# A change to a kernel

A Trainium2 kernel in raw Bass. Each change is traced through the code before it is run; then its result is given, and at the end why.

## The inputs

From the reference program:

~~~python
kernel_name = 'mk_decoder_preln_d1_seqx_r4_754e92'
~~~

The reference program's inputs, by name, type and shape:

~~~text
x: float32 [8, 512, 256]
ctx_1024: float32 [8, 64, 256]
L0_attn_qkv_w: float32 [768, 256]
L0_attn_qkv_b: float32 [768]
L0_attn_proj_w: float32 [256, 256]
L0_attn_proj_b: float32 [256]
L0_ffn_w_router: float32 [8, 256]
L0_ffn_w1_stack: float32 [8, 256, 256]
L0_ffn_w2_stack: float32 [8, 256, 256]
L0_ffn_ws1: float32 [512, 256]
L0_ffn_ws2: float32 [256, 512]
~~~

## The kernel

This version passes the check below. Parts that the changes do not touch are left out, as marked.

~~~python
from contextlib import ExitStack
import concourse.bass as bass
from concourse import mybir
F32 = mybir.dt.float32
BF16 = mybir.dt.bfloat16
F32R = mybir.dt.float32r
I32 = mybir.dt.int32
ALU = mybir.AluOpType
ACT = mybir.ActivationFunctionType
AX = mybir.AxisListType
B, S, D = 8, 512, 256
H, HD = 16, 16
P = 128
TB = S // P
KD = D // P
GH = 4
NG = H // GH
SLOTS = NG * TB
AHEAD = 7
PARTS_Q = (0, 0, 0, 1, 1, 2)
PARTS_K = (0, 1, 2, 0, 1, 0)
NS = len(PARTS_Q)
KS_ROWS = NS * HD
KM_ROWS = KS_ROWS + 2
SC = 64
E, F = 8, 256
FS = 512
NFS = FS // P
# ... lines 29 to 34 stand in the diff
C_FIRST = TB * E
C_STEPS = C_FIRST + E
C_UPTO = C_STEPS + B * TB
NCONST = C_UPTO + E * E
def decoder_layer(nc, x, ctx_n, ctx_t, wqk_t, bqk, wv_t, bv, wp_t, bp, wr_t, w1_t, w2_t, ws1_t,
                  ws2_t, ident_d, tri_d, const_d, table_d, out):
    scratch = nc.dram_tensor("qk_parts", [2, 3, 4, P, S], BF16).ap()
    x_rows = nc.dram_tensor("x_rows", [E * ROOM, D], F32).ap()
    y_rows = nc.dram_tensor("y_rows", [TILES * P, D], F32).ap()
    x_turned = nc.dram_tensor("x_turned", [B, P, KD, S], F32).ap()
    with ExitStack() as stack:
        def sem(name):
            return stack.enter_context(nc.semaphore(name))
        bank = [stack.enter_context(nc.psum_tensor(f"bank{i}", [P, 512], F32)) for i in range(8)]
        mid, end = bank[3], bank[7]
        NSB = 3
        def sb(name, shape, dt=F32):
            return stack.enter_context(nc.sbuf_tensor(name, shape, dt))
        xs = sb("xs", [P, B * TB, D])
        ident = sb("ident", [P, P])
        tri = sb("tri", [P, 2, P], BF16)
        const = sb("const", [P, NCONST])
        rank = const[:, 0:TB * E].rearrange("p (t e) -> p t e", e=E)
        first = const[:, C_FIRST:C_FIRST + E]
        steps = const[:, C_STEPS:C_STEPS + B * TB]
        upto = const[:, C_UPTO:C_UPTO + E * E].rearrange("p (a b) -> p a b", b=E)
        chosen = sb("chosen", [P, 2, B * TB, E])
        place = sb("place", [P, 2, B * TB])
        weight = sb("weight", [P, 2, B * TB])
        next_row = sb("next_row", [P, E])
        minus_half = sb("minus_half", [P, TB])
        px = sb("px", [P, TB, SC])
        xm = sb("xm", [P, TB])
        xb = sb("xb", [P, TB])
        xsum = sb("xsum", [P, TB])
        xr = sb("xr", [P, TB])
        rt = {n: sb("rt_" + n, [P, TB, E]) for n in
              ("d", "e", "eq1", "s1", "oh1", "e2", "eq2", "s2", "oh2", "row", "p1", "p2")}
        rc = {n: sb("rc_" + n, [P, TB]) for n in ("m", "m1", "sm1", "m2", "sm2", "den", "r")}
        oh = sb("oh", [P, TB, E], BF16)
        rows_i = sb("rows_i", [P, 2, TB], I32)
        zero_i = sb("zero_i", [1, E], I32)
        zeros = sb("zeros", [P, D])
        st = [sb(f"st{i}", [P, TB, 6]) for i in range(2)]
        mv = [sb(f"mv{i}", [P, TB, 2]) for i in range(2)]
        var = [sb(f"var{i}", [P, TB]) for i in range(2)]
        rstd = [sb(f"rstd{i}", [P, TB]) for i in range(2)]
        expert_i = sb("expert_i", [1, TILES], I32)
        row_i = sb("row_i", [1, TILES], I32)
        result_i = sb("result_i", [P, 2, B * TB], I32)
        result_now = sb("result_now", [P, 2, TB], I32)
        tiles = sb("tiles", [P, E])
        incl = sb("incl", [P, E])
        excl = sb("excl", [P, E])
        shift = sb("shift", [P, E])
        counted = sb("counted", [P, E])
        with ExitStack() as phase:
            def sb1(name, shape, dt=F32):
# ... lines 93 to 137 left out
        tab_t = sb("tab_t", [1, TILES])
        tab_a = sb("tab_a", [1, TILES, E])
        tab_b = sb("tab_b", [1, TILES, E])
        tab_c = sb("tab_c", [1, 2, TILES])
        tab_0 = sb("tab_0", [1, TILES])
# ... lines 143 to 219 left out
        def _(sp):
# ... lines 221 to 281 left out
                if prv2:
                    turned_store(b - 2)
                if prv:
                    context_load(b - 1)
                max_rows(b, par, 2)
                max_rows(b, par, 3)
                if nxt2:
                    for c in range(3):
                        scratch_out(b + 2, par, c)
                if nxt:
                    max_rows(b + 1, 1 - par, 0)
                if nxt2:
                    scratch_out(b + 2, par, 3)
            sp.wait_ge(tri_set, 1)
            for i in range(2):
                sp.dma_start(KS[i][KS_ROWS:KM_ROWS], tri[:, 1, :]).then_inc(ones_in, 16)
            for c in range(4):
                scratch_out(0, 0, c)
            stack_load(0, 0)
            for c in range(4):
                scratch_out(1, 1, c)
            max_rows(0, 0, 0)
            batch(0, 0)
            batch(1, 1)
            with sp.Fori(0, 2) as i:
                for u in range(2):
                    batch(2 * i + 2 + u, u)
            sp.wait_ge(q3_done, 4 * B)
            sp.dma_start(wsraw[:, 0, :], ws1_t.rearrange("p k f -> p (k f)")).then_inc(ws_in, 16)
            sp.dma_start(wsraw[:, 1, :], ws2_t.rearrange("p k f -> p (k f)")).then_inc(ws_in, 16)
            batch(6, 0)
            sp.wait_ge(s_ready, 64 * 7)
            sp.dma_start(w1raw[:], w1_t).then_inc(w1_in, 16)
            sp.dma_start(w2raw[:], w2_t).then_inc(w2_in, 16)
            batch(7, 1)
            sp.wait_ge(vmm_done, 2 * B)
            sp.wait_ge(scr_out, 64 * B)
            sp.dma_start(tab_0[:], table_d).then_inc(table_in, 16)
            turned_store(B - 2)
            context_load(B - 1)
            turned_store(B - 1)
            sp.wait_ge(zero_done, 1)
            apart(sp)
            for e in range(E):
                row = sp.value_load(zero_i[0:1, e:e + 1], min_val=0, max_val=E * ROOM - P)
                sp.dma_start(x_rows[bass.ds(row, P), :], zeros[:]).then_inc(zero_out, 16)
            def tile_load(t, i, u):
                if not (isinstance(t, int) and t < RING):
                    sp.wait_ge(tx_done, t - RING + 1)
                    apart(sp)
                row = sp.value_load(row_i[0:1, bass.ds(t, 1)], min_val=0,
                                    max_val=E * ROOM - P)
                sp.dma_start(xt[:, u, :], x_rows[bass.ds(row, P), :]).then_inc(xt_in[u], 16)
            def tile_store(t, i, u):
                sp.wait_ge(yt_done, t + 1)
                apart(sp)
                sp.dma_start(y_rows[bass.ds(P * t, P), :], yt[:, u, :]).then_inc(yt_out[u], 16)
            sp.wait_ge(table_done, 1)
# ... lines 340 to 351 stand in the diff
                sp.dma_start(out[bass.ds(b, 1)].rearrange("o (t p) d -> p (o t) d", p=P),
                             tile(b, 0, TB)).then_inc(out_done, 16)
            def half_load(b, h):
                if not (isinstance(b, int) and b == 0):
                    sp.wait_ge(xsl_done, 2 * b + h - 1)
                    apart(sp)
                src = x_turned[bass.ds(b, 1)].rearrange("o p k s -> p (o k) s")
                sp.dma_start(xs3[:, h], src[:, :, h * HB:(h + 1) * HB]).then_inc(xs3_in[h], 16)
            for h in range(2):
                half_load(0, h)
            with sp.Fori(0, B - 1) as b:
                for h in range(2):
                    half_load(b + 1, h)
                block_out(b)
            block_out(B - 1)
            sp.wait_ge(out_done, 16 * B)
        @block.tensor
        def _(pe):
            def misc_free(prev):
                if prev:
                    pe.wait_ge(prev[0], prev[1])
            def transposes(a, k, prev):
                pe.wait_ge(norm_done, TB * (a + 1))
                misc_free(prev)
                for t in range(TB):
                    mm = pe.transpose(mid[:, t * P:(t + 1) * P], xn[0][:, t, k * P:(k + 1) * P],
                                      ident[:])
                mm.then_inc(tr_done, 1)
                return xnT_done, KD * a + k + 1
            def project_qk(a, c, prev):
                pe.wait_ge(xnT_done, KD * (a + 1))
                misc_free(prev)
                for k in range(KD):
                    mm = pe.matmul(mid[:], wqk[:, k, c * P:(c + 1) * P], xnT[0][:, k, :],
                                   start=(k == 0), stop=(k == KD - 1))
                mm.then_inc(qkmm_done, 1)
                return qk_done, 4 * a + c + 1
            def project_v(a, i, prev):
                misc_free(prev)
                for t in range(2):
                    for k in range(KD):
                        mm = pe.matmul(mid[:, t * D:(t + 1) * D],
                                       xnT[0][:, k, (2 * i + t) * P:(2 * i + t + 1) * P],
                                       wv[:, k, :], start=(k == 0), stop=(k == KD - 1))
                mm.then_inc(vmm_done, 1)
                return v_done, 4 * a + 2 * i + 2
            def max_scores(a, par, m):
                if m == 0:
                    pe.wait_ge(stack_in, 16 * 2 * NS * (a + 1))
                for q in range(TB):
                    n = 4 * m + q
                    if not (isinstance(a, int) and a == 0 and n < 2):
                        pe.wait_ge(max_done, 64 * a + n - 1)
                    pe.matmul(bank[4 + n % 2][:], QS[par][0:KS_ROWS, m, q * P:(q + 1) * P],
                              KS[par][0:KS_ROWS, m, :], start=True, stop=True
                              ).then_inc(mx_ready, 1)
                    yield
            def turn_max(a, g, prev):
                pe.wait_ge(max_done, 64 * a + 16 * (g + 1))
                misc_free(prev)
                pe.transpose(end[0:GH * TB, 0:P], mneg[:, g % 2, :], ident[:]
                             ).then_inc(tm_done, 1)
                return m2_done, NG * a + g + 1
            def turn_sums(b, g, prev):
                pe.wait_ge(o_done, NG * b + g + 1)
                misc_free(prev)
                for t in range(TB):
                    mm = pe.transpose(end[:, t * P:(t + 1) * P], o_sb[:, t * P:(t + 1) * P],
                                      ident[:])
                mm.then_inc(turn_done, 1)
                return on_done, NG * b + g + 1
            def turn_heads(b, k, prev):
                pe.wait_ge(on_done, NG * (b + 1))
                misc_free(prev)
                for t in range(TB):
# ... lines 427 to 520 left out
            def batch(b, par):
# ... lines 522 to 526 left out
                for s in range(SLOTS):
# ... lines 528 to 533 left out
                    elif nxt:
                        ahead = max_scores(b + 1, 1 - par, m - SLOTS)
                    for j in range(GH):
                        scores(b, par, s, j)
                        next(ahead, None)
                        if j == 1:
                            if s > 0:
                                values(b, par, s - 1)
                            elif prv:
# ... lines 543 to 562 left out
                    if s % 4 == 1:
# ... lines 564 to 566 left out
                        elif nxt:
                            in_end = turn_max(b + 1, 0, in_end)
                    if s % 4 == 2:
                        if s > 2:
                            in_end = turn_sums(b, s // 4 - 1, in_end)
                        elif prv:
# ... lines 573 to 600 left out
            with pe.Fori(0, 2) as i:
# ... lines 602 to 662 left out
                    mm = pe.transpose(bank[4 + u % 2][:, k * P:(k + 1) * P],
                                      sq_t[:, u % 2, k * P:(k + 1) * P], ident[:])
                mm.then_inc(th_done, 1)
            def tile_down(t, u):
                pe.wait_ge(htl_done, t + 1)
                if not (isinstance(t, int) and t < 2):
                    pe.wait_ge(yt_done, t - 1)
                e = tile_expert(u)
                three_passes(bank[6 + u % 2][:, 0:D], [
                    ([hT2[i][:, u % 2, k, :] for i in range(2)],
                     [w2[i][:, bass.ds(e, 1), k, :] for i in range(2)]) for k in range(F // P)
                ]).then_inc(l2_done, 1)
            def tile_step(s, i, u):
                if not (isinstance(s, int) and s + 1 >= TILES):
                    tile_turn(s + 1, i + (u == RING - 1), (u + 1) % RING)
                if not (isinstance(s, int) and s >= TILES):
                    tile_up(s, u)
                if not (isinstance(s, int) and not 1 <= s <= TILES):
                    tile_turn_hidden(s - 1, u + RING - 1)
                if not (isinstance(s, int) and s < 2):
                    tile_down(s - 2, u + RING - 2)
                    if not (isinstance(s, int) and s + RING - 2 >= TILES):
                        load_expert(s + RING - 2, u + RING - 2)
            pe.wait_ge(table_done, 1)
            tile_turn(0, 0, 0)
            for t in range(RING):
                load_expert(t, t)
            pe.wait_ge(w1_hi, 4)
            pe.wait_ge(w1_lo, 4)
            pe.wait_ge(w2_hi, 4)
            pe.wait_ge(w2_lo, 4)
            for s in range(RING):
                tile_step(s, 0, s)
            with pe.Fori(1, TILES // RING - 1) as i:
                for u in range(RING):
                    tile_step(RING * i + u, i, u)
            for s in range(TILES - RING, TILES + 2):
                tile_step(s, s // RING, s % RING)
            def shared_up(b, h):
                pe.wait_ge(xsl_done, 2 * b + h + 1)
                for c in range(NFS):
                    if not (isinstance(b, int) and b == 0 and h == 0):
                        pe.wait_ge(relus_done, NFS * (2 * b + h - 1) + c + 1)
                    three_passes(bank[c][:, 0:HB], [
                        ([ws1[i][:, k, c * P:(c + 1) * P] for i in range(2)],
                         [xs2[i][:, h, k, :] for i in range(2)]) for k in range(KD)
                    ]).then_inc(up_done, 1)
            def shared_down(b, h):
                pe.wait_ge(hsl_done, NFS * (2 * b + h + 1))
                if not (isinstance(b, int) and b == 0):
                    pe.wait_ge(shared_done, 2 * b + h - 1)
                for t in range(2):
                    mm = three_passes(bank[4 + h][:, t * D:(t + 1) * D], [
                        ([hs[i][:, h, c, t * P:(t + 1) * P] for i in range(2)],
                         [ws2[i][:, c, :] for i in range(2)]) for c in range(NFS)])
                mm.then_inc(down_done, 1)
            pe.wait_ge(ws_hi, 2)
# ... lines 720 to 737 stand in the diff
                act.wait_ge(tr_done, KD * a + k + 1)
                if not (isinstance(a, int) and a == 0):
                    act.wait_ge(vmm_done, 2 * a)
                act.activation(xnT[0][:, k, :], mid[:], ACT.Copy).then_inc(xnT_done, 1)
            def copy_qk(a, c):
                act.wait_ge(qkmm_done, 4 * a + c + 1)
                if not (isinstance(a, int) and a == 0 and c < 2):
                    act.wait_ge(r1_done, 4 * a + c - 1)
                act.activation(qk[:, c % 2, :], mid[:], ACT.Identity, bias=bqks[:, c:c + 1]
                               ).then_inc(qk_done, 1)
            def second_part(a, c):
                act.wait_ge(r1_done, 4 * a + c + 1)
                if not (isinstance(a, int) and a == 0):
                    act.wait_ge(scr_out, 64 * a)
                act.activation(parts[:, 1, c, :], rest[:, c % 2, :], ACT.Copy).then_inc(q2_done, 1)
            def copy_o(b, g):
                act.wait_ge(pv_done, SLOTS * b + TB * (g + 1))
                if not (isinstance(b, int) and b == 0 and g == 0):
                    act.wait_ge(turn_done, NG * b + g)
                act.activation(o_sb[:], bank[6][:], ACT.Copy).then_inc(o_done, 1)
            def copy_oT(b, k):
                act.wait_ge(ont_done, KD * b + k + 1)
                if not (isinstance(b, int) and b == 0):
                    act.wait_ge(pj_done, 2 * b)
                act.activation(oT[:, k, :], end[:], ACT.Copy).then_inc(oT_done, 1)
            def copy_front(a, r, k):
                act.wait_ge(f_tr, KD * (2 * a + r) + k + 1)
                if r == 0:
                    if not (isinstance(a, int) and a == 0):
                        act.wait_ge(lg_done, a)
                    dst = xnT[1]
                else:
                    if not (isinstance(a, int) and a == 0):
                        act.wait_ge(rt_mm, a)
                        act.wait_ge(turned_out, 16 * a)
                    dst = xrT
                act.activation(dst[:, k, :], (end, mid)[r][:], ACT.Copy).then_inc(f_T, 1)
            def context_probs(a):
                act.wait_ge(xm_done, 2 * a + 2)
                if not (isinstance(a, int) and a == 0):
                    act.wait_ge(pt_done, a)
                    act.wait_ge(xr_done, a)
                for t in range(TB):
                    act.activation(px[:, t, :], mid[:, t * SC:(t + 1) * SC], ACT.Exp,
                                   bias=xb[:, t:t + 1], scale=D ** -0.5,
                                   accum_out=xsum[:, t:t + 1]).then_inc(px_done, 1)
            def copy_probs(a):
                act.wait_ge(pt_done, a + 1)
                if not (isinstance(a, int) and a == 0):
                    act.wait_ge(xpv_done, 2 * a)
                act.activation(pT[0:SC, :], mid[0:SC, :], ACT.Copy).then_inc(pT_done, 1)
            def router_exp(a):
                act.wait_ge(rt_d, a + 1)
                if not (isinstance(a, int) and a == 0):
                    act.wait_ge(rt_step, ROUTE_STEPS * a)
                act.activation(rt["e"][:], rt["d"][:], ACT.Exp).then_inc(rt_e, 1)
            def batch(b, par):
                prv2, prv, nxt, nxt2 = flags(b)
                for s in range(SLOTS):
# ... lines 797 to 813 left out
                    if s % 4 == 0:
                        if s > 0:
                            copy_o(b, s // 4 - 1)
                        elif prv:
# ... lines 818 to 837 left out
            with act.Fori(0, 2) as i:
# ... lines 839 to 888 left out
                if not (isinstance(t, int) and t < RING):
                    act.wait_ge(yt_out[u % RING], 16 * i)
                act.activation(yt[:, u % RING, :], bank[6 + u % 2][:, 0:D], ACT.Copy
                               ).then_inc(yt_done, 1)
            def tile_step(s, i, u):
                if not (isinstance(s, int) and s + 1 >= TILES):
                    tile_hi(s + 1, u + 1)
                if not (isinstance(s, int) and s >= TILES):
                    tile_relu(s, u)
                if not (isinstance(s, int) and not 1 <= s <= TILES):
                    tile_hidden_hi(s - 1, u + 1)
                if not (isinstance(s, int) and s < 2):
                    tile_result(s - 2, i - (u < 2), (u + RING - 2) % RING)
            act.wait_ge(rows_out, 16 * 2 * TB * B)
            act.wait_ge(turned_out, 16 * B)
            tile_hi(0, 0)
            for s in range(2 * RING):
                tile_step(s, s // RING, s % RING)
            with act.Fori(2, TILES // RING - 1) as i:
                for u in range(RING):
                    tile_step(RING * i + u, i, u)
            for s in range(TILES - RING, TILES + 2):
                tile_step(s, s // RING, s % RING)
            def shared_hi(b, h):
                act.wait_ge(xs3_in[h], 16 * (b + 1))
                if not (isinstance(b, int) and b == 0):
                    act.wait_ge(up_done, NFS * (2 * b + h - 1))
                act.activation(xs2[0][:, h].rearrange("p k s -> p (k s)"),
                               xs3[:, h].rearrange("p k s -> p (k s)"), ACT.Copy
                               ).then_inc(xsh_done, 1)
            def shared_relu(b, h):
                n = NFS * (2 * b + h)
                for c in range(NFS):
                    act.wait_ge(up_done, n + c + 1)
                    if not (isinstance(b, int) and b == 0 and h == 0):
                        act.wait_ge(sqs_done, n - NFS + c + 1)
                    act.activation(relu_s[:, c, :], bank[c][:, 0:HB], ACT.Relu
                                   ).then_inc(relus_done, 1)
            def shared_square(b, h):
                n = NFS * (2 * b + h)
                for c in range(NFS):
                    act.wait_ge(relus_done, n + c + 1)
                    if not (isinstance(b, int) and b == 0 and h == 0):
                        act.wait_ge(hsl_done, n - NFS + c + 1)
                    act.activation(sq_s[:, c, :], relu_s[:, c, :], ACT.Square
                                   ).then_inc(sqs_done, 1)
            def shared_hidden_hi(b, h):
                n = NFS * (2 * b + h)
                if not (isinstance(b, int) and b == 0):
                    act.wait_ge(down_done, 2 * b + h - 1)
                for c in range(NFS):
                    act.wait_ge(sqs_done, n + c + 1)
                    act.activation(hs[0][:, h, c, :], sq_s[:, c, :], ACT.Copy
                                   ).then_inc(hsh_done, 1)
            act.wait_ge(w2_lo, 4)
            act.wait_ge(ws_in, 32)
            act.activation(ws1[0][:].rearrange("p k f -> p (k f)"), wsraw[:, 0, :], ACT.Copy
# ... lines 946 to 971 stand in the diff
                if first:
                    dve.wait_ge(x_in[a], 16)
                if not (isinstance(a, int) and a == 0):
                    dve.wait_ge(mv_done, TB * a)
                apart(dve)
                for t in range(TB):
                    dve.bn_stats(st[0][:, t, :], tile(a, t)[:, 0]).then_inc(bn_done, 1)
                    yield
                if not (isinstance(a, int) and a == 0):
                    dve.wait_ge(norm_done, TB * a)
                dve.wait_ge(bn_done, TB * (a + 1))
                apart(dve)
                for t in range(TB):
                    dve.bn_aggr(mv[0][:, t, :], st[0][:, t, :]).then_inc(mv_done, 1)
                yield
                dve.wait_ge(mv_done, TB * (a + 1))
                if not (isinstance(a, int) and a == 0):
                    dve.wait_ge(rstd_done, a)
                dve.tensor_scalar(var[0][:], mv[0][:, :, 1], EPS, None, ALU.add).then_inc(var_done, 1)
            def norm(a):
                dve.wait_ge(rstd_done, a + 1)
                if not (isinstance(a, int) and a == 0):
                    dve.wait_ge(tr_done, KD * a)
                for t in range(TB):
                    dve.tensor_scalar(xn[0][:, t, :], tile(a, t)[:, 0], mv[0][:, t, 0:1],
                                      rstd[0][:, t:t + 1], ALU.subtract, ALU.mult
                                      ).then_inc(norm_done, 1)
                    yield
            def first_part(a, c):
                dve.wait_ge(qk_done, 4 * a + c + 1)
                if not (isinstance(a, int) and a == 0):
                    dve.wait_ge(scr_out, 64 * a)
                apart(dve)
                dve.tensor_copy(parts[:, 0, c, :], qk[:, c % 2, :]).then_inc(q1_done, 1)
            def copy_v(a, par, i):
                dve.wait_ge(vmm_done, 2 * a + i + 1)
                if i == 0 and not (isinstance(a, int) and a < 2):
                    dve.wait_ge(pv_done, SLOTS * (a - 1))
                for t in range(2):
                    dve.tensor_tensor(
                        VO[par][:, 2 * i + t, :, 1:1 + HD],
                        mid[:, t * D:(t + 1) * D].rearrange("p (h d) -> p h d", d=HD),
                        bvs[:].rearrange("p (h d) -> p h d", d=HD), ALU.add
                    ).then_inc(v_done, 1)
            def maxima(a, m):
                g = m // GH
                for q in range(TB):
                    n = 4 * m + q
                    dve.wait_ge(mx_ready, 64 * a + n + 1)
                    if m % GH == 0 and q == 0 and not (isinstance(a, int) and a == 0 and g < 2):
                        dve.wait_ge(tm_done, NG * a + g - 1)
                    dve.tensor_reduce(mneg[:, g % 2, m % GH * TB + q:m % GH * TB + q + 1],
                                      bank[4 + n % 2][:], AX.X, ALU.max, negate=True
                                      ).then_inc(max_done, 1)
                    yield q
            def split_max(a, g):
                G = NG * a + g
# ... lines 1029 to 1216 left out
            def batch(b, par):
                prv2, prv, nxt, nxt2 = flags(b)
                routing = iter(())
                for s in range(SLOTS):
# ... lines 1221 to 1246 left out
                    elif nxt:
# ... lines 1248 to 1257 left out
                    elif s != 5:
# ... lines 1259 to 1263 left out
                    if s % 4 == 1:
                        if s // 4 + 1 < NG:
                            split_max(b, s // 4 + 1)
                        elif nxt:
                            split_max(b + 1, 0)
                    if s % 4 == 2:
                        if s > 2:
                            normalise(b, s // 4 - 1)
                        elif prv:
# ... lines 1273 to 1311 left out
            with dve.Fori(0, 2) as i:
# ... lines 1313 to 1367 left out
            step(dve.tensor_tensor(tab_a[:], tab_t[:].unsqueeze(2).to_broadcast([1, TILES, E]),
                                   incl[0:1, :].unsqueeze(1).to_broadcast([1, TILES, E]),
# ... lines 1370 to 1374 left out
            step(dve.tensor_tensor(tab_b[:], tab_a[:],
                                   fin_c[0:1, 0, 0:E].unsqueeze(1).to_broadcast([1, TILES, E]),
# ... lines 1377 to 1403 left out
            def tile_step(s, u):
                if not (isinstance(s, int) and s + 1 >= TILES):
                    tile_lo(s + 1, u + 1)
                if not (isinstance(s, int) and s >= TILES):
# ... lines 1408 to 1416 left out
                                       shift[:].unsqueeze(1).to_broadcast([P, B * TB, E]),
                                       ALU.mult))
                step(dve.tensor_reduce(fin_c[:, i], fin_a[:], AX.X, ALU.add))
            step(dve.tensor_tensor(result_i[:], place[:], fin_c[:], ALU.subtract))
            dve.tensor_copy(result_now[:], result_i[:, :, 0:TB]).then_inc(now_done, 1)
            with dve.Fori(1, TILES // RING - 1) as i:
                for u in range(RING):
                    tile_step(RING * i + u, u)
            for s in range(TILES - RING, TILES + 1):
                tile_step(s, s % RING)
            def shared_lo(b, h):
                dve.wait_ge(xsh_done, 2 * b + h + 1)
                if not (isinstance(b, int) and b == 0):
                    dve.wait_ge(up_done, NFS * (2 * b + h - 1))
                dve.tensor_tensor(xs2[1][:, h].rearrange("p k s -> p (k s)"),
                                  xs3[:, h].rearrange("p k s -> p (k s)"),
                                  xs2[0][:, h].rearrange("p k s -> p (k s)").bitcast(F32),
                                  ALU.subtract).then_inc(xsl_done, 1)
            def shared_hidden_lo(b, h):
                n = NFS * (2 * b + h)
                if not (isinstance(b, int) and b == 0):
                    dve.wait_ge(down_done, 2 * b + h - 1)
                for c in range(NFS):
                    dve.wait_ge(hsh_done, n + c + 1)
                    dve.tensor_tensor(hs[1][:, h, c, :], sq_s[:, c, :],
                                      hs[0][:, h, c, :].bitcast(F32), ALU.subtract
                                      ).then_inc(hsl_done, 1)
            def shared_add(b, h):
                dve.wait_ge(down_done, 2 * b + h + 1)
                x2 = tile(b, 2 * h, 2)
                dve.tensor_tensor(x2, bank[4 + h][:].rearrange("p (t d) -> p t d", t=2), x2,
                                  ALU.add).then_inc(shared_done, 1)
            def experts_add(b, h):
                dve.wait_ge(shared_done, 2 * b + h + 1)
                for t in (2 * h, 2 * h + 1):
                    dve.wait_ge(got_in[t], 32 * (b + 1))
                    x1 = tile(b, t)[:, 0]
                    dve.scalar_tensor_tensor(
                        out=x1, in0=got[:, t, 0, :],
                        scalar=weight[:, 0, bass.ds(b * TB + t, 1)],
                        in1=x1, op0=ALU.mult, op1=ALU.add).then_inc(add1_done, 1)
                for t in (2 * h, 2 * h + 1):
                    dve.wait_ge(add1_done, TB * b + t + 1)
                    x1 = tile(b, t)[:, 0]
                    dve.scalar_tensor_tensor(
                        out=x1, in0=got[:, t, 1, :],
                        scalar=weight[:, 1, bass.ds(b * TB + t, 1)],
                        in1=x1, op0=ALU.mult, op1=ALU.add).then_inc(add2_done, 1)
            def next_results(b):
                for t in range(TB):
                    dve.wait_ge(got_in[t], 32 * b)
                apart(dve)
                dve.tensor_copy(result_now[:], result_i[:, :, bass.ds(b * TB, TB)]
                                ).then_inc(now_done, 1)
            for i in range(2):
                dve.wait_ge(ws_hi, i + 1)
                (ws, raw) = ((ws1, wsraw[:, 0, :]), (ws2, wsraw[:, 1, :]))[i]
# ... lines 1474 to 1496 stand in the diff
        @block.gpsimd
        def _(pool):
            def inverse_std(a):
                pool.wait_ge(var_done, a + 1)
                if not (isinstance(a, int) and a == 0):
                    pool.wait_ge(norm_done, TB * a)
                pool.tensor_tensor(rstd[0][:], var[0][:], minus_half[:], ALU.pow
                                   ).then_inc(rstd_done, 1)
            def add_bias(a):
                pool.wait_ge(norm_done, TB * (a + 1))
                apart(pool)
                for t in range(TB):
                    xt = tile(a, t)[:, 0]
                    pool.tensor_tensor(xt, xt, bps[:], ALU.add).then_inc(xb_done, 1)
            def first_rest(a, c):
                pool.wait_ge(q1_done, 4 * a + c + 1)
                if not (isinstance(a, int) and a == 0 and c < 2):
                    pool.wait_ge(q3_done, 4 * a + c - 1)
                    pool.wait_ge(q2_done, 4 * a + c - 1)
                pool.tensor_tensor(rest[:, c % 2, :], qk[:, c % 2, :], parts[:, 0, c, :],
                                   ALU.subtract).then_inc(r1_done, 1)
            def third_part(a, c):
                pool.wait_ge(q2_done, 4 * a + c + 1)
                pool.tensor_tensor(parts[:, 2, c, :], rest[:, c % 2, :], parts[:, 1, c, :],
                                   ALU.subtract).then_inc(q3_done, 1)
            def row_inverse_std(a, r):
                n = 2 * a + r
                pool.wait_ge(f_var, n + 1)
                if not (isinstance(a, int) and a == 0 and r == 0):
                    pool.wait_ge(f_norm, TB * n)
                pool.tensor_tensor(rstd[1][:], var[1][:], minus_half[:], ALU.pow
                                   ).then_inc(f_rstd, 1)
            def scatter_rows(a, tiles=range(TB)):
                if tiles[0] == 0:
                    pool.wait_ge(rows_done, a + 1)
                    apart(pool)
                for t in tiles:
                    for i in range(2):
                        pool.indirect_dma_start(
                            x_rows, bass.IndirectOffsetOnAxis(ap=rows_i[:, i, t:t + 1], axis=0),
                            normed(a, 1)[:, t, :], None).then_inc(rows_out, 16)
            def batch(b, par):
                prv2, prv, nxt, nxt2 = flags(b)
                for s in range(SLOTS):
                    if prv2 and s == 0:
                        row_inverse_std(b - 2, 1)
                    if nxt2 and s == 2:
                        inverse_std(b + 2)
                    if nxt2 and s == 4:
                        add_bias(b + 2)
                    if prv and s == 9:
                        row_inverse_std(b - 1, 0)
                    if nxt2 and 10 <= s < 14:
                        first_rest(b + 2, s - 10)
                    if nxt2 and 11 <= s < 15:
                        third_part(b + 2, s - 11)
                    if prv2 and s >= 12:
# ... lines 1554 to 1569 left out
            with pool.Fori(0, 2) as i:
# ... lines 1571 to 1591 left out
            for u in range(RING):
                pool.wait_ge(yt_out[u], 16 * (TILES // RING))
            fetch_results(0)
            with pool.Fori(1, B) as b:
                fetch_results(b)
def kernel(x, ctx_1024, L0_attn_qkv_w, L0_attn_qkv_b, L0_attn_proj_w, L0_attn_proj_b,
# ... lines 1598 to 1618 left out
    ins = {
# ... lines 1620 to 1628 left out
        "table": np.arange(TILES, dtype=np.float32)[None],
# ... lines 1630 to 1637 left out
~~~

## The check

Each version is built for the chip and then run in the instruction-level simulator with its race detector on. The run must end, and the outputs must be finite and agree with the reference within bounds. A version can fail by a data race, a semaphore race, a deadlock, NaN or inf, wrong values, a read of memory that it has not written, or a refusal by the build. The simulator fills memory that was never written with NaN and refuses most reads of bytes that still belong to an earlier tile.

## Change 1, to the kernel above

~~~diff
--- before.py
+++ after.py
@@ -29,6 +29,7 @@
 ROOM = B * S + P
 TILES = B * S * 2 // P + E
 RING = 4
+LAG = 2
 ROUTE_STEPS = 18
 HB = S // 2
 EPS = 1e-5
@@ -340,12 +341,16 @@
             sp.wait_ge(zero_out, 16 * E)
             for t in range(RING):
                 tile_load(t, 0, t)
-            with sp.Fori(0, TILES // RING - 1) as i:
+            for t in range(RING, 2 * RING):
+                tile_load(t, 1, t - RING)
+                if t - RING >= LAG:
+                    tile_store(t - RING - LAG, 0, t - RING - LAG)
+            with sp.Fori(1, TILES // RING - 1) as i:
                 for u in range(RING):
                     tile_load(RING * i + u + RING, i + 1, u)
-                    tile_store(RING * i + u, i, u)
-            for u in range(RING):
-                tile_store(TILES - RING + u, TILES // RING - 1, u)
+                    tile_store(RING * i + u - LAG, i, (u - LAG) % RING)
+            for t in range(TILES - RING - LAG, TILES):
+                tile_store(t, t // RING, t % RING)
             def block_out(b):
                 sp.wait_ge(add2_done, TB * (b + 1))
                 apart(sp)
@@ -720,18 +725,17 @@
             pe.wait_ge(ws_lo, 2)
             pe.wait_ge(yt_done, TILES)
             pe.wait_ge(htl_done, TILES)
-            shared_up(0, 0)
-            shared_up(0, 1)
-            shared_down(0, 0)
+            for h in range(2):
+                shared_up(0, h)
             def shared_block(b):
-                shared_up(b, 0)
-                shared_down(b - 1, 1)
-                shared_up(b, 1)
-                shared_down(b, 0)
+                for h in range(2):
+                    shared_up(b, h)
+                    shared_down(b - 1, h)
             shared_block(1)
             with pe.Fori(2, B) as b:
                 shared_block(b)
-            shared_down(B - 1, 1)
+            for h in range(2):
+                shared_down(B - 1, h)
         @block.scalar
         def _(act):
             def copy_xT(a, k):
@@ -946,26 +950,20 @@
                            ).then_inc(ws_hi, 1)
             act.activation(ws2[0][:].rearrange("p k f -> p (k f)"), wsraw[:, 1, :], ACT.Copy
                            ).then_inc(ws_hi, 1)
-            for h in range(2):
-                shared_hi(0, h)
-            shared_relu(0, 0)
-            shared_square(0, 0)
-            shared_hidden_hi(0, 0)
-            def shared_block(b):
-                shared_relu(b - 1, 1)
-                shared_hi(b, 0)
-                shared_square(b - 1, 1)
-                shared_hidden_hi(b - 1, 1)
-                shared_relu(b, 0)
-                shared_hi(b, 1)
-                shared_square(b, 0)
-                shared_hidden_hi(b, 0)
-            shared_block(1)
-            with act.Fori(2, B) as b:
+            shared_hi(0, 0)
+            def shared_block(b, more=True):
+                for h in range(2):
+                    shared_relu(b, h)
+                    if h == 0:
+                        shared_hi(b, 1)
+                    elif more:
+                        shared_hi(b + 1, 0)
+                    shared_square(b, h)
+                    shared_hidden_hi(b, h)
+            shared_block(0)
+            with act.Fori(1, B - 1) as b:
                 shared_block(b)
-            shared_relu(B - 1, 1)
-            shared_square(B - 1, 1)
-            shared_hidden_hi(B - 1, 1)
+            shared_block(B - 1, False)
         @block.vector
         def _(dve):
             def stats(a, first):
@@ -1474,23 +1472,24 @@
                 dve.tensor_tensor(ws[1][:].rearrange("p k f -> p (k f)"), raw,
                                   ws[0][:].rearrange("p k f -> p (k f)").bitcast(F32),
                                   ALU.subtract).then_inc(ws_lo, 1)
-            for h in range(2):
-                shared_lo(0, h)
-            shared_hidden_lo(0, 0)
-            def shared_block(b):
-                shared_lo(b, 0)
-                shared_hidden_lo(b - 1, 1)
-                shared_add(b - 1, 0)
-                experts_add(b - 1, 0)
-                shared_lo(b, 1)
-                shared_hidden_lo(b, 0)
-                shared_add(b - 1, 1)
-                experts_add(b - 1, 1)
-                next_results(b)
+            shared_lo(0, 0)
+            def shared_block(b, more=True):
+                for h in range(2):
+                    if h == 0:
+                        shared_lo(b, 1)
+                    elif more:
+                        shared_lo(b + 1, 0)
+                    if not (isinstance(b, int) and b == 0):
+                        shared_add(b - 1, h)
+                        experts_add(b - 1, h)
+                        if h == 1:
+                            next_results(b)
+                    shared_hidden_lo(b, h)
+            shared_block(0)
             shared_block(1)
-            with dve.Fori(2, B) as b:
+            with dve.Fori(2, B - 1) as b:
                 shared_block(b)
-            shared_hidden_lo(B - 1, 1)
+            shared_block(B - 1, False)
             for h in range(2):
                 shared_add(B - 1, h)
                 experts_add(B - 1, h)
~~~

### Trace

1. The hunks, in order.
 - Constants: `LAG = 2` is new.
 - SP tile loop: the stores move later. It touches `xt`, `yt`, `x_rows`, `y_rows`, `tx_done`, `yt_done`, `xt_in`, `yt_out`.
 - PE shared phase: `shared_down` now follows `shared_up` by two half-blocks (banks 0 to 3 and 4+h; `hsl_done`, `shared_done`, `down_done`).
 - ACT shared phase: new order of `shared_hi`, relu, square, hidden_hi (`xs2[0]`, `relu_s`, `sq_s`, `hs[0]`; `xs3_in`, `up_done`).
 - DVE shared phase: `shared_lo` is hoisted ahead of the adds (`xs2[1]`, `hs[1]`, `add2_done`, `xsl_done`).
 - The SP loop holding `half_load` and `block_out` lies outside every hunk, so it stands as printed.

2. SP tile counts. TILES = 8*512*2/128 + 8 = 72, and TILES // RING = 18. Loads: 0..3, then 4..7, then `RING * i + u + RING` for i = 1..16, giving 8..71. Stores: t = 6 and 7 give tiles 0 and 1; the loop gives 4i+u-2, from 2 (i=1, u=0) to 65 (i=16, u=3); the tail `range(66, 72)` gives the last six. That is 2 + 64 + 6 = 72, each once. Slot `(u - LAG) % RING` at i=1, u=0 is 2 for tile 2, and tile 66 has slot 2. Each `yt_out[u]` ends at 16*18, which is what the pool waits for.

3. Can the later stores stall the tile ring? Store t follows load t+6, which waits `tx_done >= t + 3`, the turn of tile t+2. PE issues that turn in step t+1, by name after `tile_down(t - 2)`, whose wait is `yt_done >= t - 3`, that is result t-4. That result needs the store of t-8, issued long before. Result t+4, which waits for store t, comes in ACT step t+6, later than the turn of t+2. The printed waits leave slack; the body of `tile_turn` is left out. Slot reuse stays guarded by `act.wait_ge(yt_out[u % RING], 16 * i)`.

4. PE shared order by hand: up(0,0), up(0,1), then for b = 1: up(1,0), down(0,0), up(1,1), down(0,1). Is bank 4+h overwritten before its add? down(b,h) waits `shared_done >= 2b+h-1`; the add of (b-1,h) has index 2b+h-2, so its completion makes exactly that count. Banks 0 to 3 are guarded by `relus_done`: up(1,0) asks for 4+c+1, the relu of (0,1) at column c.

5. ACT first trips: hi(0,0), relu(0,0), hi(0,1), square(0,0), hidden_hi(0,0), relu(0,1), hi(1,0), square(0,1), hidden_hi(0,1). hi(1,0) needs `xs3_in[0] >= 32` and `up_done >= 4`. DVE block 0 runs lo(0,0), lo(0,1), hidden_lo(0,0), lo(1,0), hidden_lo(0,1). square(0,1) waits on hsl_done of (0,0), which DVE gives after lo(0,1), and hi(0,1) already precedes it on ACT. Block 0 drains. For `hs`, hidden_hi(1,0) waits `down_done >= 1`, down(0,0), which needs only up(1,0) before it. That also moves.

6. Who loads `xs3` for the hoisted halves? SP: `half_load(0, 0)`, `half_load(0, 1)`, then with b = 0: half_load(1,0) waiting `xsl_done >= 1`, half_load(1,1) waiting `xsl_done >= 2`, then `block_out(0)`. So `xs3_in[0]` reaches 32 and both halves of block 1 arrive. half_load(2,0) belongs to the trip b = 1, behind `block_out(0)` on the same SP stream.

7. What does `block_out(0)` need? Its line is `sp.wait_ge(add2_done, TB * (b + 1))`, that is 4. `experts_add` adds 2 to `add2_done` per half, so experts_add(0,0) and experts_add(0,1) must both have finished. Does DVE reach experts_add(0,1) without block 2's data? `shared_block(1)` on DVE, h = 0: lo(1,1), shared_add(0,0), experts_add(0,0), hidden_lo(1,0). At h = 1 the first thing is `elif more: shared_lo(b + 1, 0)`, which is lo(2,0), with `more` true. Only after it come shared_add(0,1) and experts_add(0,1).

8. Follow lo(2,0). It waits `xsh_done >= 2*2 + 0 + 1` = 5. The fifth increment is hi(2,0) on ACT, in block 1 after relu(1,1). That waits `act.wait_ge(xs3_in[0], 16 * 3)` = 48. The third 16 on `xs3_in[0]` comes only from half_load(2,0), whose DMA SP has not issued because it stands at `block_out(0)`, with `add2_done` at 2 of 4. The cycle: SP waits for experts_add(0,1); DVE stands before it at `xsh_done`; ACT waits for `xs3_in[0]`; that waits for SP. Nothing else in the printed lines increments these semaphores.

9. Does some other engine break it? PE can run down(0,1) and stops at up(2,0), wanting `xsl_done >= 5`. The pool's fetch of block 1's results depends on `now_done` from next_results(1), also behind lo(2,0). None of them feeds `xs3_in[0]`. Timing does not matter, since each engine takes its own instruction stream in order and synchronises only through semaphores, as the Trainium skill's architecture page puts it. In the earlier order DVE ran experts_add(0,1) before any lo(2,·), so the cycle is new.

10. Remaining places. The final calls with `False` skip lo(8,0) and hi(8,0), so no index overruns. The loops `act.Fori(1, B - 1)` and `dve.Fori(2, B - 1)` cover the blocks once each. `next_results(b)` keeps its place after experts_add(b-1,1). No new operand is introduced, and no unordered access appeared in the steps above.

11. Weighing. The wait cycle of steps 7 and 8 is met on every schedule in `shared_block(1)` of DVE and ACT. No earlier fault was found in the tile ring or in block 0. The forecast is that the run will stop with SP, ACT and DVE waiting on each other.

Verdict before the run: it deadlocks (chance of passing: 3 in 100).

### Result

The version deadlocked.

~~~text
DeadlockException: Deadlock detected!
simulate(): machine quiescent with 5 timeline(s) still parked — deadlock:
  Core 0: DVE waits for ACT, ACT waits for SP, SP waits for DVE.
  The program has branches, so an instruction said to be still to come may never run.
  Core 0: DVE is stuck at I-11862 (EventSemaphore, just before kernel.py:1429): xsh_done (Sem213) is 4 and must be >= 5. ACT I-8293 (Activation, kernel.py:920) adds 1 on each pass of its loop, and ACT is stuck in that loop at I-12975; 2 more instructions would add to it.
  Core 0: ACT is stuck at I-12975 (FusedRegOps, just before kernel.py:920): xs3_in0 (Sem211) is 32 and must be >= 48. SP I-951 (DMACopy, kernel.py:364) adds 16 on each pass of its loop, and SP is stuck in that loop at I-962.
  Core 0: SP is stuck at I-962 (EventSemaphore, just before kernel.py:357): add2_done (Sem228) is 2 and must be >= 4. DVE I-11872 (TensorScalarPtr, kernel.py:1459) would add 1, but comes 6 instructions after I-11862, where DVE is stuck; 13 more instructions would add to it.
  Core 0: PL is stuck at I-12692 (EventSemaphore): now_done (Sem221) is 1 and must be >= 2. DVE I-11880 (TensorCopy, kernel.py:1467) would add 1, but comes 10 instructions after I-11862, where DVE is stuck; 2 more instructions would add to it.
  Core 0: PE is stuck at I-12949 (FusedRegOps, just before kernel.py:637): xsl_done (Sem214) is 4 and must be >= 5. DVE I-11863 (TensorTensor, kernel.py:1429) would add 1, but comes 1 instruction after I-11862, where DVE is stuck; 3 more instructions would add to it.
~~~

## Trying a fix

Steps 6 to 8 found this fault: DVE at `xsh_done` 4 of 5, ACT at `xs3_in0` 32 of 48, SP at `add2_done` 2 of 4. PE and pool only follow DVE. The hoisted `shared_lo(b + 1, 0)` needs `half_load(b + 2, 0)` issued before `block_out(b)`.

~~~diff
--- before.py
+++ after.py
@@ -365,8 +365,11 @@
             for h in range(2):
                 half_load(0, h)
-            with sp.Fori(0, B - 1) as b:
-                for h in range(2):
-                    half_load(b + 1, h)
+            half_load(1, 0)
+            with sp.Fori(0, B - 2) as b:
+                half_load(b + 1, 1)
+                half_load(b + 2, 0)
                 block_out(b)
+            half_load(B - 1, 1)
+            block_out(B - 2)
             block_out(B - 1)
             sp.wait_ge(out_done, 16 * B)
~~~

`half_load(2, 0)` now waits only for `xsl_done` 3, given by lo(1,0) in DVE block 0, so `xs3_in[0]` reaches 48 before `block_out(0)`. Each load still follows the last reader of its half, and the counts end at 16*8 per half and eight stores. The new loads need no later add. The remaining risk is a second fault in the reordered adds or in the left-out `fetch_results`, which the stop hid; it looks small. Chance of passing: 90 in 100.

The patched version passed the check.

The run confirms that every engine drains with the new load order; it does not cover a chip, where the patched version was not run. The patch cures the fault and keeps the new orders of PE, ACT and DVE. Only the h = 0 loads move a block ahead, and no printed overlap is given up. In the cause, "`shared_lo(b + 1, 0)`" counts by DVE's `b`, one above SP's; by SP's it is lo(b+2,0).

## Why change 1 failed

The rule comes from the code: SP issues in program order, so a load that stands behind `block_out(b)` cannot feed work that an engine does before its last add of block b.

In the kernel before the change the same SP lines were safe, because DVE ran `experts_add(0, 1)` before lo(2,0).

A chip would hang too (not run): the engines have separate in-order streams and meet only at these semaphores, and the cycle does not depend on timing.

The trace in hindsight. The forecast was right, by the right cause. Steps 6 to 8 decided it, and step 9's PE stop at up(2,0) held as well.

One aside in step 5 is false: "which needs only up(1,0) before it". `shared_down(0, 0)` also waits `hsl_done >= 4`, the four DVE increments of hidden_lo(0,0). DVE gives these in its block 0, so the conclusion there stands.

Step 3 left `tile_turn`'s body open, and said so. The first run settles that the tile ring drained, in the simulator, since the engines reached the shared phase. The patched version passed with only SP's load order changed, so the check found no second fault.

To carry over. When a change hoists a next block's work ahead of the current block's finishing work on one engine, follow that work back to the load that feeds it, and check that the loading queue does not first wait for the finishing work now placed behind it.
